# A change to a kernel

A Trainium2 kernel in raw Bass. Each change is traced through the code before it is run; then its result is given, and at the end why.

## The inputs

The reference program's inputs, by name, type and shape:

~~~text
x: float32 [3125, 256]
src: int32 [103125]
dst: int32 [103125]
edge_attr_2: float32 [103125, 2]
edge_type_16: int32 [103125]
L0_gnn_W_forward: float32 [64, 256]
L0_gnn_W_reverse: float32 [64, 256]
L0_gnn_attn_forward: float32 [1, 4, 64]
L1_gnn_W_self: float32 [256, 256]
L1_gnn_W_neigh: float32 [256, 256]
L2_gnn_Wf: float32 [16, 256, 256]
L2_gnn_Wb: float32 [16, 256, 256]
L2_gnn_loop_weight: float32 [256, 256]
L2_gnn_forward_bias: float32 [256]
L2_gnn_backward_bias: float32 [256]
L2_gnn_self_bias: float32 [256]
L3_gnn_W_P_w: float32 [256, 128]
L3_gnn_W_P_b: float32 [128]
L3_gnn_W_pos: float32 [1, 128]
L3_gnn_q1: float32 [128, 128]
L3_gnn_k1: float32 [128, 128]
L3_gnn_v1: float32 [128, 128]
L3_gnn_ln1_s: float32 [128]
L3_gnn_ln1_b: float32 [128]
L3_gnn_q2: float32 [128, 128]
L3_gnn_k2: float32 [128, 128]
L3_gnn_v2: float32 [128, 128]
L3_gnn_ln2_s: float32 [128]
L3_gnn_ln2_b: float32 [128]
L3_gnn_inv_w: float32 [128, 256]
L3_gnn_inv_b: float32 [256]
~~~

## The kernel

This version passes the check below. Parts that the changes do not touch are left out, as marked.

~~~python
import struct
from contextlib import ExitStack
import concourse.bass as bass
from concourse import mybir
def gnn_program(nc, x, src, dst, src_real, etype, attr, wf, wr, wft, wrt, attnt, w_self, w_neigh, rel_f, rel_b, loop_w,
                bias_f, bias_b, bias_self, wp, wp_b, w_pos, q1, k1, v1, ln1_s, ln1_b, q2, k2, v2, ln2_s, ln2_b,
                inv_w, inv_b, out, layers=4):
    f32, i32 = mybir.dt.float32, mybir.dt.int32
    ALU, ACT, AX = mybir.AluOpType, mybir.ActivationFunctionType, mybir.AxisListType
    P = 128
    N, C = 3125, 256
    NP = x.shape[0]
    NB = NP // P
    EP = src.shape[0]
    EC = EP // P
# ... lines 16 to 18 left out
    T = -(-(EC + NB) // (G * R)) * G * R
    NG = T // G
    TP = T + 1
    HEADS, F0 = 4, 64
    HEADS_DVE = 2
    ROW0 = F0 + HEADS
    MAXK = 32
# ... lines 26 to 33 left out
    SW = NCH * CHUNK
# ... lines 35 to 40 left out
    LOWEST = -3.4028234663852886e38
    NO_EDGE = struct.unpack("f", struct.pack("i", (1 << 29) | (1 << 11)))[0]
    ctx = ExitStack()
    with ctx:
        def sb(name, shape, dt=f32):
            return ctx.enter_context(nc.sbuf_tensor(name, shape, dt))
        def dram(name, shape):
            return nc.dram_tensor(name, shape, f32).ap()
        sems = {}
        def sem(name):
            if name not in sems:
                sems[name] = ctx.enter_context(nc.semaphore(name))
            return sems[name]
        def after(eng, name, value):
            if not (isinstance(value, int) and value <= 0):
                eng.wait_ge(sem(name), value)
# ... lines 57 to 67 left out
        x_sb = sb("x_sb", [P, NB * C])
# ... lines 69 to 74 left out
        msg = sb("msg", [P, R * G * 264])
        acc = sb("acc", [P, 6600])
        big1 = sb("big1", [P, NB * C])
        big2 = sb("big2", [P, NB * C])
        wring = sb("wring", [P, 2, 2, 512])
        xs = sb("xs", [P, 5, 256])
        xts = sb("xts", [P, 5, 256])
# ... lines 82 to 84 left out
        ident = sb("ident", [P, P])
# ... lines 86 to 94 left out
        small = sb("small", [P, 3 * 104])
        top8 = sb("top8", [P, 4, 8])
# ... lines 97 to 105 left out
        moments = sb("moments", [P, NB * 11])
        cols = sb("cols", [P, 8])
        ps = ctx.enter_context(nc.psum_tensor("ps", [P, 8, 512], f32))
# ... lines 109 to 113 left out
        table1 = dram("table1", [NP, C])
# ... lines 115 to 119 left out
        x3 = x_sb[:, :].rearrange("p (b c) -> p b c", c=C)
# ... lines 121 to 163 left out
        tab1 = acc[:, 0:5 * 512]
# ... lines 165 to 170 left out
        left = big2[:, 4 * EC:4 * EC + SW]
# ... lines 172 to 189 left out
        WP, WP_POS, LN1_S, LN1_B, LN2_S, LN2_B, EPS5, EPS6 = [cols[:, i:i + 1] for i in range(8)]
# ... lines 191 to 198 left out
        def bc(ap, shape):
            return ap.to_broadcast(shape)
        STAGES, AGAIN = ["e0", "e1", "e2f", "e2b", "e3a", "e3b"], "e0x"
        turn = {s: n for n, s in enumerate(STAGES)} | {AGAIN: 0}
# ... lines 203 to 230 left out
        def one_hot(dve, s, slots, words, n, h):
            loc = slots[:, bass.ds(n * (G * words), G * words)].rearrange("p (t w) -> p t w", w=words)[:, :, 2:3]
            nc.vector.tensor_tensor(onehot[:, h, :, :], bc(here[s].unsqueeze(1), [P, G, P]),
                                    bc(loc, [P, G, P]), ALU.is_equal).then_inc(sem(of(s, "tile_onehot")), 1)
# ... lines 235 to 239 left out
        def adder(dve, s, block, n, bank, width, whole=False):
            of_tile = tile_blocks(block, n, mybir.EngineType.DVE)
            def add(k):
# ... lines 243 to 246 left out
                nc.vector.tensor_tensor(acc[:, bass.ds(b * width, width)], acc[:, bass.ds(b * width, width)],
                                        ps[:, bank + k, 0:width], ALU.add).then_inc(sem(of(s, "tile_added")), 1)
# ... lines 249 to 257 left out
        def sum_pe(pe, s, width, loop=groups):
# ... lines 259 to 264 left out
        def sum_dve(dve, s, slots, words, block, width, loop=groups):
# ... lines 266 to 277 left out
        DENSE = {"d0": (x_sb, 256, 2 * ROW0), "d1": (x_sb, 256, 512)}
        first = {s: NB * n for n, s in enumerate(DENSE)}
        def blocks(eng, body):
            body(0)
            with eng.Fori(1, NB // 5) as it:
                body(it)
        def dense_act(act, s):
            src_sb, width, _ = DENSE[s]
            def stage_block(it, j):
                nc.scalar.activation(xs[:, j, 0:width], src_sb[:, bass.ds((5 * it + j) * width, width)],
                                     ACT.Copy).then_inc(sem("block_xs"), 1)
            def body(it, more=True):
                for j in range(5):
                    after(act, "block_out", first[s] + 5 * it + j - 4)
                    after(act, "block_tr", first[s] + 5 * it + j + 1)
                    nc.scalar.activation(xts[:, j, 0:width], ps[:, j % 2, 0:width], ACT.Copy)\
                        .then_inc(sem("block_xt"), 1)
                    if more:
                        stage_block(it + 1, j)
                if s == "d0":
                    for j in range(5):
                        after(act, "block_out", first[s] + 5 * it + j + 1)
                        nc.scalar.activation(
                            node_sc[:, bass.ds(5 * it + j, 1), :, :].rearrange("p b w a -> p (b w) a"),
                            ps[:, 2 + j, 0:2 * ROW0].rearrange("p (w c) -> p w c", w=2)[:, :, F0:ROW0], ACT.Copy)\
                            .then_inc(sem("d0_sc"), 1)
                        nc.scalar.activation(tab0[:, bass.ds((5 * it + j) * (2 * ROW0), 2 * ROW0)], ps[:, 2 + j, 0:2 * ROW0],
                                             ACT.Copy).then_inc(sem("block_ev"), 1)
            after(act, "block_tr", first[s])
            for j in range(5):
                stage_block(0, j)
            body(0)
            with act.Fori(1, NB // 5 - 1) as it:
                body(it)
            body(NB // 5 - 1, more=False)
        def dense_pe(pe, s, weights):
            _, width, wide = DENSE[s]
            kin = width // P
            def product(it, j):
                after(pe, "block_xt", first[s] + 5 * it + j + 1)
                after(pe, "block_ev", first[s] + 5 * it + j - 4)
                for k in range(kin):
                    last = nc.tensor.matmul(ps[:, 2 + j, 0:wide], xts[:, j, k * P:(k + 1) * P],
                                            weights[:, k, 0:wide], start=(k == 0), stop=(k == kin - 1))
                last.then_inc(sem("block_out"), 1)
            def body(it):
                for j in range(5):
                    after(pe, "block_xs", first[s] + 5 * it + j + 1)
                    after(pe, "block_xt", first[s] + 5 * it + j - (1 if j else 0))
                    for k in range(kin):
                        last = nc.tensor.transpose(ps[:, j % 2, k * P:(k + 1) * P], xs[:, j, k * P:(k + 1) * P],
                                                   ident[:, :])
                    last.then_inc(sem("block_tr"), 1)
                    if j:
                        product(it, j - 1)
                product(it, 4)
            blocks(pe, body)
        def table_store(sp, s, table, width, tab, whole):
            def body(it):
                after(sp, "block_ev", first[s] + 5 * it + 5)
                rows_of = tab[:, bass.ds(it * (5 * width), 5 * width)] if whole else tab[:, 0:5 * width]
# ... lines 339 to 345 stand in the diff
            r3_i = rec_d.bitcast(i32).rearrange("p (f w) -> p f w", w=KD)
            kbf, mask, scan, rank = scratch_gd
            dve.wait_ge(sem("gd_loaded"), 16 * 5)
            link(nc.vector.tensor_scalar(kb_i, key_i, 7, None, ALU.logical_shift_right))
            nc.vector.tensor_copy(r3[:, :, 3:5], attr_sb.rearrange("p (f w) -> p f w", w=2))
# ... lines 351 to 356 left out
        def count_bin(dve, b):
            kbf, mask, scan, rank = scratch_gd
            nc.vector.tensor_scalar(mask, kbf, iota[:, bass.ds(b, 1)], 0.0, ALU.is_equal, ALU.add,
                                    accum_out=cnt[:, bass.ds(b, 1)]).then_inc(sem("gd_count"), 1)
            dve.wait_ge(sem("gd_count"), b + 1)
        def rank_bin(dve, b, steps):
            kbf, mask, scan, rank = scratch_gd
            nc.vector.tensor_scalar(mask, kbf, iota[:, bass.ds(b, 1)], 0.0, ALU.is_equal, ALU.add,
                                    accum_out=cnt[:, bass.ds(b, 1)]).then_inc(steps, 1)
# ... lines 366 to 368 left out
            nc.vector.scalar_tensor_tensor(scan, scan, base[:, bass.ds(b, 1)], mask, ALU.add, ALU.mult).then_inc(steps, 1)
# ... lines 370 to 379 left out
        def sort_tiles(dve, link):
            dve.sem_inc(sem("sort_counted"), 1)
# ... lines 382 to 385 left out
            dve.sem_inc(sem("sort_tiles"), 1)
# ... lines 387 to 398 left out
            for half in range(2):
                part = slice(half * (T // 2), (half + 1) * (T // 2))
# ... lines 401 to 420 left out
        def pack_codes(dve, link):
# ... lines 422 to 429 left out
            dve.sem_inc(sem("gs_replaced"), 1)
        def top_of(dve, r, steps):
            after(dve, "gs_replaced", steps + 1)
            dve.nop(nofuse=True)
            nc.vector.max(top8[:, r, :], left).then_inc(sem("gs_top"), 1)
        def less_top(dve, r, steps):
            after(dve, "gs_top", steps + 1)
            dve.nop(nofuse=True)
            nc.vector.match_replace(left, top8[:, r, :], left, LOWEST).then_inc(sem("gs_replaced"), 1)
# ... lines 439 to 462 left out
        def code_tables(dve, link):
            dve.wait_ge(sem("sort_totals"), 2)
            whole_tiles(dve, ps[0:NB, 5, COLUMN:COLUMN + 1], 1, tend_i, tend, link)
            dve.sem_inc(sem("sort_tiles"), 1)
# ... lines 467 to 535 left out
        def all_max_dve(dve, name, out, link):
            dve.sem_inc(sem("all_max"), 1)
# ... lines 538 to 540 left out
            dve.sem_inc(sem("all_max_diag"), 1)
            dve.wait_ge(sem("all_max_all"), ALL_MAX[name])
            link(nc.vector.tensor_copy(out, ps[:, 7, P:P + HEADS]))
        def all_max_pe(pe, name):
            pe.wait_ge(sem("all_max"), ALL_MAX[name])
            nc.tensor.transpose(ps[0:HEADS, 7, 0:P], small[:, 0:HEADS], ident[:, :]).then_inc(sem("all_max_rows"), 1)
# ... lines 547 to 550 left out
        def e0_act(act, s):
# ... lines 552 to 569 left out
            def step(n, h, left):
                if left > 1:
                    reverse(n + 1, (h + 1) % R)
                exponents(n, h)
# ... lines 574 to 583 left out
        def e0_dve(dve, s):
# ... lines 585 to 591 left out
            def step(n, h):
# ... lines 593 to 614 left out
                nc.vector.tensor_tensor(sc0[:, h, :].rearrange("p (g a) -> p g a", a=HEADS), raw,
                                        bc(shift.unsqueeze(1), [P, G, HEADS]), ALU.subtract).then_inc(sem(of(s, "e0_scores")), 1)
                after(dve, of(s, "tile_sum"), G * (n - R + 1))
                places = bc(rec[:, :, 2:3], [P, G, P])
                heres = bc(iota[:, :].unsqueeze(1), [P, G, P])
                nc.vector.tensor_tensor(onehot[:, h, 0:G // 2, :], heres[:, 0:G // 2, :], places[:, 0:G // 2, :], ALU.is_equal)
                add(2)
                nc.vector.tensor_tensor(onehot[:, h, G // 2:G, :], heres[:, G // 2:G, :], places[:, G // 2:G, :], ALU.is_equal)\
# ... lines 623 to 627 left out
                add(3)
            def finish():
                weighted(NG - 1, (NG - 1) % R)
                add_tiles(dve, s, block_d, NG - 2, 0, W0)
                add_tiles(dve, s, block_d, NG - 1, G, W0)
# ... lines 633 to 664 stand in the diff
            return NB * NORMED[s] + value
        def per_block(s, value):
            return NB * STRETCH[s] + value
        def per_chunk(s, value):
            return len(CHUNKS) * NORMED[s] + value
        def slots_after(lag):
            steps = []
            for m in range(NB):
                steps.append(max(CHUNKS[CHUNK_OF[m]][1] - 1 + lag, steps[-1] + 1 if steps else 0))
            return {step: m for m, step in enumerate(steps)}
        chain = [0]
        def done(ins):
            chain[0] += 1
            ins.then_inc(sem("vector"), 1)
# ... lines 679 to 690 stand in the diff
        def mean_block(dve, s, m, stats):
            stat6, mean_var, _, _, _ = MOMENTS[s]
            after(dve, "vector", stats)
            nc.vector.bn_aggr(mean_var[:, m, :], stat6[:, m, :]).then_inc(sem(tr(s, "mean")), 1)
        def root_chunk(act, s, c, eps):
            a, b = CHUNKS[c]
            _, mean_var, std, _, _ = MOMENTS[s]
            after(act, tr(s, "mean"), per_norm(s, b))
            nc.scalar.activation(std[:, a:b], mean_var[:, a:b, 1], ACT.Sqrt, bias=eps).then_inc(sem(tr(s, "root")), 1)
        def scale_chunk(dve, s, c):
            a, b = CHUNKS[c]
            _, mean_var, std, rstd, shifted = MOMENTS[s]
            after(dve, tr(s, "root"), per_chunk(s, c + 1))
            link(nc.vector.reciprocal(rstd[:, a:b], std[:, a:b]))
            nc.vector.scalar_tensor_tensor(shifted[:, a:b], mean_var[:, a:b, 0], -1.0, rstd[:, a:b], ALU.mult, ALU.mult)\
                .then_inc(sem(tr(s, "scale")), 1)
        def norm_block(act, s, m, dst, src):
            _, _, _, rstd, shifted = MOMENTS[s]
            after(act, tr(s, "scale"), per_chunk(s, CHUNK_OF[m] + 1))
            nc.scalar.activation(dst, src, ACT.Identity, bias=shifted[:, m:m + 1], scale=rstd[:, m:m + 1])\
                .then_inc(sem(tr(s, "normed")), 1)
        def x_of(m):
            return x_sb[:, m * C:(m + 1) * C]
# ... lines 714 to 724 left out
        def kv_act(act, s, m):
            after(act, tr(s, "kv"), per_block(s, m + 1))
            nc.scalar.activation(kv_of(m), ps[:, KV_BANK[m % 2], 0:2 * D], ACT.Copy).then_inc(sem(tr(s, "tabled")), 1)
# ... lines 728 to 741 left out
        def project_out(dve, q, m, s):
# ... lines 743 to 750 left out
            nc.vector.tensor_tensor(
                projtab[:, slot, m % 5, :].rearrange("p (r c) -> p r c", r=2),
                ps[:, m % 5, :].rearrange("p (r c) -> p r c", r=2),
                bc(bias[:, 1, :].unsqueeze(1), [P, 2, C]), ALU.add).then_inc(sem("pf_ev"), 1)
# ... lines 755 to 760 left out
        def relate_dve(dve):
# ... lines 762 to 766 left out
            stats = {}
# ... lines 768 to 780 left out
        def relate_act(act):
            def turned(u):
                after(act, "xt_turned", u[-1] + 1)
                nc.scalar.activation(xt_all[:, :, u[0] * P:(u[-1] + 1) * P].rearrange("p k (i n) -> p i k n", n=P),
                                     ps[:, TURN_BANK[u[0] // 2 % 3], 0:len(u) * C].rearrange("p (i k n) -> p i k n", k=2, n=P),
                                     ACT.Copy).then_inc(sem("xt_all"), len(u))
# ... lines 787 to 793 left out
        def relate_pe(pe):
            def turn(m):
                after(pe, tr("t1", "normed"), per_norm("t1", m + 1))
                after(pe, "xt_all", m // 2 * 2 - 4)
                for k in range(2):
                    last = nc.tensor.transpose(ps[:, TURN_BANK[m // 2 % 3], (m % 2 * 2 + k) * P:(m % 2 * 2 + k + 1) * P],
                                               x_of(m)[:, k * P:(k + 1) * P], ident[:, :])
                last.then_inc(sem("xt_turned"), 1)
# ... lines 802 to 817 left out
        def self_act(act, m):
            after(act, "self_mm", m + 1)
            nc.scalar.activation(x_of(m), ps[:, SELF_BANK[m % 3], 0:C], ACT.Copy).then_inc(sem("self_out"), 1)
        def groups_then(eng, body, unit):
            ahead = -(-(NB + 2) // R) * R
# ... lines 823 to 831 left out
        def enter_dve(dve):
# ... lines 833 to 836 left out
            stats = {}
            both = big2[:, :].rearrange("p (h b d) -> p h b d", h=2, d=D)
            def take(m):
                after(dve, tr("t2", "q"), per_block("t2", m + 1))
                nc.vector.tensor_copy(both[:, :, m, :], ps[:, Q_BANK[m % 2], 0:2 * D].rearrange("p (h d) -> p h d", h=2))\
                    .then_inc(sem(tr("t2", "q_out")), 1)
            def biased(c):
                after(dve, tr("t2", "x_t"), per_block("t2", 5 * c + 5))
                part = x_sb[:, 5 * c * C:(5 * c + 5) * C].rearrange("p (b w) -> p b w", w=C)
# ... lines 846 to 861 left out
        def enter_act(act):
            def turned(m):
                after(act, tr("t2", "x_t"), per_block("t2", m + 1))
                after(act, "t2_p", m - 4)
                nc.scalar.activation(xts[:, m % 5, :], ps[:, XT_BANK[m % 2], 0:C], ACT.Copy).then_inc(sem("t2_xt"), 1)
            def embedded(m):
                after(act, "t2_p", m + 1)
                after(act, tr("t2", "kv"), per_block("t2", m - 4))
                nc.scalar.activation(embt_of(m), ps[:, ET_BANK[m % 2], 0:P], ACT.Identity, bias=WP)\
                    .then_inc(sem(tr("t2", "embt")), 1)
# ... lines 872 to 882 left out
        def enter_pe(pe):
            def turn(m):
                after(pe, tr("t2", "normed"), per_norm("t2", m + 1))
                after(pe, "t2_xt", m - 1)
                for k in range(2):
                    last = nc.tensor.transpose(ps[:, XT_BANK[m % 2], k * P:(k + 1) * P], x_of(m)[:, k * P:(k + 1) * P], ident[:, :])
                last.then_inc(sem(tr("t2", "x_t")), 1)
# ... lines 890 to 895 left out
            def project(m):
# ... lines 897 to 899 left out
                nc.tensor.matmul(ps[:, Q_BANK[m % 2], D:2 * D], embt_of(m), w_qkv["e3a"][:, 0:D], start=True, stop=True)\
                    .then_inc(sem(tr("t2", "q")), 1)
                after(pe, tr("t2", "tabled"), per_block("t2", m - 1))
                nc.tensor.matmul(ps[:, KV_BANK[m % 2], 0:2 * D], embt_of(m), w_qkv["e3a"][:, D:3 * D], start=True, stop=True)\
                    .then_inc(sem(tr("t2", "kv")), 1)
# ... lines 905 to 925 left out
        def between_dve(dve):
# ... lines 927 to 930 left out
            def scaled(c):
                part = emb3[:, 5 * c:5 * c + 5, :]
# ... lines 933 to 935 left out
            stats, shares = {}, {0: shares_chunk(dve, 0)}
# ... lines 937 to 968 left out
        def turn_emb(pe, s, m):
            after(pe, tr(s, "normed"), per_norm(s, m + 1))
            after(pe, tr(s, "embt"), per_block(s, m - 1))
            nc.tensor.transpose(ps[:, XT_BANK[m % 2], 0:P], emb_of(m), ident[:, :]).then_inc(sem(tr(s, "x_t")), 1)
# ... lines 973 to 980 left out
        def leave_dve(dve):
            s = "t4"
            stats, shares = {}, {0: shares_chunk(dve, 0)}
# ... lines 984 to 1002 left out
        def leave_act(act):
# ... lines 1004 to 1009 left out
            def summed(m):
                after(act, "t5_y", m + 1)
                nc.scalar.activation(x_of(m), ps[:, Y_BANK[m % 4], 0:C], ACT.Copy).then_inc(sem("t5_x"), 1)
# ... lines 1013 to 1051 left out
        def att_act(act, s):
# ... lines 1053 to 1062 left out
            def step(n, h, left):
                exponents(n, h)
                if left > 2:
                    transposed(n + 2, (h + 2) % R)
# ... lines 1067 to 1069 left out
        def att_pe(pe, s):
# ... lines 1071 to 1090 left out
            def step(n, h, left):
                if not isinstance(n, int) or n > 1:
                    sums(n - 2, (h - 2) % R)
                if left > 1:
                    queries(n + 1, (h + 1) % R)
                if left > 2:
                    transposes(n + 2, (h + 2) % R)
# ... lines 1098 to 1103 left out
        def att_dve(dve, s):
            start = NG * ATTENTIONS.index(s)
            def step(n, h, left):
                older = not isinstance(n, int) or n > 1
                add = adder(dve, s, block_s, n - 2, 4, W3) if older else lambda k: None
                after(dve, "att_q", start + n + 1)
                after(dve, f"rows_ready{h}", gathered(s, n, h))
                nc.vector.tensor_tensor(qk3[:, h, :, :], ps[:, 2 + h % 2, :].rearrange("p (g d) -> p g d", d=D),
                                        rows4[:, h, :, 0:D], ALU.mult).then_inc(sem("att_qk"), 1)
                add(0)
                dve.wait_ge(sem("att_qk"), start + n + 1)
                nc.vector.tensor_reduce(att[:, 0, :], qk3[:, h, :, :].rearrange("p g (a d) -> p (g a) d", d=HD),
                                        AX.X, ALU.add).then_inc(sem("att_red"), 1)
                add(1)
                dve.wait_ge(sem("att_red"), start + n + 1)
                after(dve, "att_p", start + n - 1)
                nc.vector.tensor_scalar(att[:, 1 + h % 2, :], att[:, 0, :], 10.0, -10.0, ALU.min, ALU.max)\
                    .then_inc(sem("att_att"), 1)
                if left > 2:
                    after(dve, "tile_sum", tiles0[s] + G * (n - R + 3))
                    one_hot(dve, s, slots_s, KS, n + 2, (h + 2) % R)
                add(2)
                if not isinstance(n, int) or n > 0:
                    weighted(n - 1, (h - 1) % R)
                add(3)
            def weighted(n, h):
                after(dve, "att_p", start + n + 1)
                nc.vector.tensor_tensor(
                    res3[:, h, :, 0:D].rearrange("p g (a d) -> p g a d", d=HD),
                    rows4[:, h, :, D:2 * D].rearrange("p g (a d) -> p g a d", d=HD),
                    bc(res3[:, h, :, D:W3].unsqueeze(3), [P, G, H3, HD]), ALU.mult).then_inc(sem("att_res"), 1)
# ... lines 1135 to 1142 left out
        def _(sp):
            def edges(a):
                return a.rearrange("(p f) -> p f", p=P)
            def weight(dst_ap, src_ap, name):
                sp.dma_start(dst_ap, src_ap).then_inc(sem(name), 16)
            weight(key_i, edges(dst), "gd_loaded")
            with nc.allow_non_contiguous_dma(reason="one word a partition, once"):
                weight(next_i, edges(dst)[1:P, 0:1], "gd_loaded")
            weight(other_i, edges(src_real), "gd_loaded")
            weight(etype_i, edges(etype), "gd_loaded")
            weight(attr_sb, attr.rearrange("(p f) w -> p (f w)", p=P), "gd_loaded")
            weight(first_src, src_real.rearrange("(a n) -> a n", a=1)[0:1, 0:1].partition_broadcast(P), "first_edge")
            weight(first_attr, attr[0:1, :].partition_broadcast(P), "first_edge")
            weight(x3, x.rearrange("(b p) c -> p b c", p=P), "x_loaded")
            for k in range(2):
                weight(wring[:, 0, k, 0:F0], wft[k * P:(k + 1) * P, :], "w_loaded")
                weight(wring[:, 0, k, ROW0:ROW0 + F0], wrt[k * P:(k + 1) * P, :], "w_loaded")
            weight(wring[0:F0, 1, 0, 0:C], wf, "w_loaded")
            weight(wring[0:F0, 1, 0, C:2 * C], wr, "w_loaded")
            weight(wring[0:F0, 1, 1, 0:HEADS], attnt, "w_loaded")
            sp.wait_ge(sem("fill"), 2)
            weight(codes.rearrange("r w -> (r w)")[0:T * P].rearrange("(p t) -> p t", p=P), slots_s[:, 0:T], "gs_filled")
            sp.wait_ge(sem("fill_edge"), 1)
            weight(recs_d[OFF:OFF + P * TP, :].rearrange("(p t) w -> p (t w)", p=P), slots_d[:, :], "gd_filled")
            weight(recs_d[EP:OFF, :].rearrange("(p t) w -> p (t w)", p=P), slots_d[:, 0:(OFF - EP) // P * KD], "gd_filled")
# ... lines 1168 to 1173 stand in the diff
            def records_load(n, h):
                after(sp, f"records_loaded{h}", (16 * G // R) * (n - h))
                _, starts = nc.values_load_multi_w_load_instructions(
                    tile_first[0:1, bass.ds(n * G, G)], engines=(mybir.EngineType.SP,), min_val=0, max_val=OFF + (T - 1) * P,
                    skip_runtime_bounds_check_because="128 * tile, less what blocks before fell short, or OFF more")
                for k in range(G):
                    sp.dma_start(slots_d[:, bass.ds((n * G + k) * KD, KD)], recs_d[bass.ds(starts[k], P), :])\
                        .then_inc(sem(f"records_loaded{h}"), 16)
# ... lines 1182 to 1194 stand in the diff
                def w_load(q, s):
                    for k in range(2):
                        for r in range(2):
                            sp.dma_start(wring[:, s, k, r * C:(r + 1) * C],
                                         rk[bass.ds(q * 2 + r, 1), k, :, :].rearrange("a p c -> p (a c)"))\
# ... lines 1200 to 1202 left out
                def pairs(q, s, more):
                    for g in range(NB // 5):
                        after(sp, "pf_ev", NB * q + 5 * g + 5)
                        for r in range(2):
                            sp.dma_start(table2f[bass.ds((q * 2 + r) * NP + g * 5 * P, 5 * P), :]
# ... lines 1208 to 1218 left out
                sp.wait_ge(sem("pf_done"), 1)
# ... lines 1220 to 1230 left out
                sp.wait_ge(sem("codes_turned"), 1)
# ... lines 1232 to 1243 left out
            if layers > 3:
# ... lines 1245 to 1260 left out
                def table_rows(s, table):
                    for c in range(NB // 5):
                        after(sp, tr(s, "tabled"), per_block(s, 5 * c + 5))
                        sp.dma_start(table[5 * c * P:(5 * c + 5) * P, :].rearrange("(j p) w -> p j w", p=P),
                                     big1[:, 5 * c * 2 * D:(5 * c + 5) * 2 * D].rearrange("p (j w) -> p j w", w=2 * D))\
                            .then_inc(sem("table_stored"), 16)
# ... lines 1267 to 1274 left out
                sp.dma_start(out[full * P:N, :], x_sb[0:N - full * P, full * C:(full + 1) * C]).then_inc(sem("out_stored"), 16)
                sp.wait_ge(sem("out_stored"), 16 * (NB // 5 + 1))
        @block_.gpsimd
        def _(pool):
            pool.iota(iota_i[:, :], [[1, P]], base=0, channel_multiplier=0).then_inc(sem("iota"), 1)
            pool.iota(iota_t_i, [[1, T]], base=0, channel_multiplier=0).then_inc(sem("iota"), 1)
            pool.memset(ident[:, :], 0.0).then_inc(sem("consts"), 1)
# ... lines 1282 to 1299 left out
            pool.sem_inc(sem("gd_scattered"), 1)
# ... lines 1301 to 1303 left out
            pool.wait_ge(sem("table_stored"), TABLE_STORED["d0"])
            gather_loop(pool, "e0", table0, 2 * ROW0, sd_i, KD, 0, rows_scored(pool, "e0"))
            pool.wait_ge(sem("e0_known"), 1)
            once_more = nc.gpsimd.value_load(again[0:1, 0:1])
            with pool.If(once_more != 0):
                gather_loop(pool, AGAIN, table0, 2 * ROW0, sd_i, KD, 0, rows_scored(pool, AGAIN))
            if layers > 1:
# ... lines 1311 to 1317 stand in the diff
                pool.nop(nofuse=True)
                place_codes(pool)
            if layers > 2:
                for s in range(2):
                    pool.wait_ge(sem(f"pf_stored{s}"), 32 * PAIRS * (NB // 5) // 2)
# ... lines 1323 to 1327 left out
            if layers > 3:
                clear_sums(pool, "t2_x")
                pool.wait_ge(sem("table_stored"), TABLE_STORED["t2"])
                gather_loop(pool, "e3a", table3[0], 2 * D, ss_i, KS, 0, rows_weighted(pool, "e3a"))
                clear_sums(pool, "att_emb")
                pool.wait_ge(sem("table_stored"), TABLE_STORED["t3"])
                gather_loop(pool, "e3b", table3[1], 2 * D, ss_i, KS, 0, rows_weighted(pool, "e3b"))
        @block_.scalar
        def _(act):
            act.wait_ge(sem("w0_scores"), 1)
            for k in range(2):
                nc.scalar.activation(wring[:, 0, k, F0:ROW0], ps[:, 2, k * HEADS:(k + 1) * HEADS], ACT.Copy)
                last = nc.scalar.activation(wring[:, 0, k, ROW0 + F0:2 * ROW0], ps[:, 2, (2 + k) * HEADS:(3 + k) * HEADS], ACT.Copy)
            last.then_inc(sem("w0_done"), 1)
            act.wait_ge(sem("x_loaded"), 16)
            dense_act(act, "d0")
            e0_act(act, "e0")
            act.wait_ge(sem("e0_known"), 1)
            once_more = nc.scalar.value_load(again[0:1, 0:1])
            with act.If(once_more != 0):
# ... lines 1348 to 1357 stand in the diff
                    if q == PAIRS // 2:
                        after(act, "pb_mm", m * PAIRS)
                        nc.scalar.activation(xts[:, 0, :].rearrange("p (k n) -> p k n", k=2), xt_all[:, :, bass.ds(m * P, P)],
                                             ACT.Copy).then_inc(sem("pb_xt"), 1)
                groups_beside(act, lambda n, h: None, pb_xt)
                act.wait_ge(sem("loop_loaded"), 16 * 3)
                nc.scalar.activation(w_loop, w_loop, ACT.Copy, scale=2.0).then_inc(sem("loop_twice"), 1)
                for m in range(NB):
                    self_act(act, m)
            if layers > 3:
                act.wait_ge(sem("w_loaded"), W_LOADED["t2"])
# ... lines 1369 to 1371 left out
                between_act(act)
                att_act(act, "e3b")
                leave_act(act)
        @block_.vector
        def _(dve):
# ... lines 1377 to 1382 stand in the diff
            link(nc.vector.tensor_copy(sd3_i[:, :, 0:1], bc(first_src.unsqueeze(1), [P, TP, 1])))
            link(nc.vector.tensor_copy(sd3[:, :, 3:5], bc(first_attr.unsqueeze(1), [P, TP, 2])))
            dve.sem_inc(sem("fill_edge"), 1)
            kbf = scratch_gd[0]
# ... lines 1387 to 1406 left out
            dve.sem_inc(sem("gd_known"), 1)
# ... lines 1408 to 1413 left out
            dve.sem_inc(sem("gd_done"), 1)
# ... lines 1415 to 1417 left out
            dve.sem_inc(sem("attr_ranged"), 1)
# ... lines 1419 to 1424 left out
            part = [small[:, 32 + 100 * w:32 + 100 * w + NB * HEADS].rearrange("p (b a) -> p b a", a=HEADS) for w in range(2)]
# ... lines 1426 to 1435 left out
            step, finish = e0_dve(dve, "e0")
            groups(dve, step)
            finish()
            link(nc.vector.tensor_reduce(small[:, 0:HEADS], max0[:, :].rearrange("p (g a) -> p a g", a=HEADS), AX.X, ALU.max))
            all_max_dve(dve, "top", under, link)
            link(nc.vector.tensor_reduce(small[:, 8:9], under, AX.X, ALU.min))
            link(nc.vector.tensor_scalar(again[0:1, 0:1], small[0:1, 8:9], -FAR, None, ALU.is_lt))
            dve.sem_inc(sem("e0_known"), 1)
            once_more = nc.vector.value_load(again[0:1, 0:1])
            with dve.If(once_more != 0):
                nc.vector.memset(acc[:, :], 0.0).then_inc(sem("again_ready"), 1)
                nc.vector.tensor_tensor(shift, shift, under, ALU.add).then_inc(sem("again_ready"), 1)
                dve.wait_ge(sem("again_ready"), 2)
                nc.vector.memset(under, 0.0).then_inc(sem("again_ready"), 1)
                dve.wait_ge(sem("again_ready"), 3)
                step, finish = e0_dve(dve, AGAIN)
# ... lines 1452 to 1457 stand in the diff
            link(nc.vector.tensor_scalar(eps0, eps0, 1e-10, None, ALU.mult))
# ... lines 1459 to 1499 stand in the diff
                    return None
                def group(n, h, begin=plain, end=plain):
                    later = not isinstance(n, int) or n > 0
                    if later:
# ... lines 1504 to 1532 left out
                for k in range(NSG // 8):
                    steps = 3 * SORT_IT + k
                    group(n, n % R, lambda n: top_of(dve, 0, steps), lambda n: less_top(dve, 0, steps))
                    nc.vector.tensor_copy(singles[:, k * 8:k * 8 + 8], top8[:, 0, :]).then_inc(sem("gs_kept"), 1)
# ... lines 1537 to 1549 left out
                dve.sem_inc(sem("sort_counted"), 1)
# ... lines 1551 to 1563 left out
                dve.sem_inc(sem("gs_rows"), 1)
                group(COUNTED + 7, (COUNTED + 7) % R)
                code_rows(dve, bin_s, eq_s, tab_s, iota[:, 0:NSG], look_s, pos_s, junk_s, to_s, NSG, link)
                dve.sem_inc(sem("gs_rows"), 1)
# ... lines 1568 to 1584 left out
            if layers > 2:
# ... lines 1586 to 1597 left out
                dve.sem_inc(sem("pf_done"), 1)
# ... lines 1599 to 1611 left out
                def pb_out(m, q):
                    after(dve, "pb_mm", m * PAIRS + q + 1)
                    after(dve, f"pb_stored{q % 4}", m * (16 * PAIRS // 4) + 16 * (q // 4))
                    nc.vector.tensor_tensor(
                        pb_ring[:, q % 4, :].rearrange("p (r c) -> p r c", r=2),
                        ps[:, 4 + q % 4, :].rearrange("p (r c) -> p r c", r=2),
                        bc(bias[:, 1, :].unsqueeze(1), [P, 2, C]), ALU.add).then_inc(sem("pb_ev"), 1)
# ... lines 1619 to 1628 left out
                dve.sem_inc(sem("e2f_done"), 1)
                sum_dve(dve, "e2b", slots_s, KS, block_s, C + 1)
                dve.wait_ge(sem("w_loaded"), W_LOADED["t2"])
                link(nc.vector.tensor_tensor(WP, WP, WP_POS, ALU.add))
                dve.sem_inc(sem("cols_ready"), 1)
# ... lines 1634 to 1646 left out
        def _(pe):
            pe.wait_ge(sem("consts"), 6)
            pe.wait_ge(sem("w_loaded"), W_LOADED["d0"])
            for d in range(2):
                for k in range(2):
                    last = nc.tensor.matmul(ps[:, 2, (2 * d + k) * HEADS:(2 * d + k + 1) * HEADS],
                                            wring[0:F0, 1, 0, d * C + k * P:d * C + (k + 1) * P],
                                            wring[0:F0, 1, 1, 0:HEADS], start=True, stop=True)
            last.then_inc(sem("w0_scores"), 1)
            pe.wait_ge(sem("w0_done"), 1)
            dense_pe(pe, "d0", wring[:, 0, :, :])
            pe.wait_ge(sem("block_ev"), first["d0"] + NB)
# ... lines 1659 to 1661 left out
            groups(pe, e0_sums(pe, "e0"))
            all_max_pe(pe, "top")
            pe.wait_ge(sem("e0_known"), 1)
            once_more = nc.tensor.value_load(again[0:1, 0:1])
            with pe.If(once_more != 0):
# ... lines 1667 to 1673 stand in the diff
                    for n in range(R):
                        body(n, n)
                    for i in range(1, COUNTED // R):
                        for h in range(R):
                            body(i * R + h, h)
# ... lines 1679 to 1726 left out
            if layers > 3:
                pe.wait_ge(sem("w_loaded"), W_LOADED["t2"])
                enter_pe(pe)
                pe.wait_ge(sem(tr("t2", "q_out")), per_block("t2", NB))
                pe.wait_ge(sem(tr("t2", "tabled")), per_block("t2", NB))
                att_pe(pe, "e3a")
                between_pe(pe)
                pe.wait_ge(sem(tr("t3", "q_out")), per_block("t3", NB))
                pe.wait_ge(sem(tr("t3", "tabled")), per_block("t3", NB))
                att_pe(pe, "e3b")
                leave_pe(pe)
def kernel(x, src, dst, edge_attr_2, edge_type_16, L0_gnn_W_forward, L0_gnn_W_reverse, L0_gnn_attn_forward,
# ... lines 1739 to 1753 left out
    ins = {name: nc.dram_tensor(f"in_{name}", a.shape, mybir.dt.from_np(a.dtype), kind="ExternalInput").ap()
# ... lines 1755 to 1777 left out
~~~

## The check

Each version is built for the chip and then run in the instruction-level simulator with its race detector on. The run must end, and the outputs must be finite and agree with the reference within bounds. A version can fail by a data race, a semaphore race, a deadlock, NaN or inf, wrong values, a read of memory that it has not written, or a refusal by the build. The simulator fills memory that was never written with NaN and refuses most reads of bytes that still belong to an earlier tile.

## Change 1, to the kernel above

~~~diff
--- before.py
+++ after.py
@@ -339,7 +339,8 @@
                 sp.dma_start(table[bass.ds(it * (5 * P), 5 * P), :].rearrange("(j p) w -> p j w", p=P),
                              rows_of.rearrange("p (j w) -> p j w", w=width)).then_inc(sem("table_stored"), 16)
             blocks(sp, body)
-        TABLE_STORED = {s: 16 * (NB // 5) * (n + 1) for n, s in enumerate(["d0", "d1", "t2", "t3"])}
+        TABLE_STORED = {s: 16 * (NB // 5) * (n + 1) for n, s in enumerate(["d0", "t2", "t3"])}
+        TOP_STORED = [16 * len(range(h, NB // 5, 2)) for h in range(2)]
         W_LOADED = {"d0": 16 * 7, "d1": 16 * (7 + 4), "t2": 16 * (7 + 4 + 2 + 6 + 1 + 3 + 6)}
         def sort_keys(dve, link):
             r3 = rec_d.rearrange("p (f w) -> p f w", w=KD)
@@ -633,32 +634,12 @@
                 dve.wait_ge(sem(of(s, "tile_added")), T)
                 dve.wait_ge(sem(of(s, "e0_max")), NG // R)
             return step, finish
-        NORMS = {s: n + 1 for n, s in enumerate(["n0"])}
-        def norm_act(act, s):
-            act.wait_ge(sem("norm_var"), NORMS[s])
-            nc.scalar.activation(small[:, 32:32 + NB], small[:, 0:NB], ACT.Sqrt).then_inc(sem("norm_std"), 1)
-        def norm_dve(dve, s, y, width, eps, link, scratch=big1):
-            stats = scratch[:, 0:NB * 6].rearrange("p (b w) -> p b w", w=6)
-            mean_var = scratch[:, NB * 6:NB * 8].rearrange("p (b w) -> p b w", w=2)
-            for b in range(NB):
-                last = nc.vector.bn_stats(stats[:, b, :], y[:, b, :])
-            link(last)
-            for b in range(NB):
-                last = nc.vector.bn_aggr(mean_var[:, b, :], stats[:, b, :])
-            link(last)
-            nc.vector.tensor_scalar(small[:, 0:NB], mean_var[:, :, 1], eps, None, ALU.add).then_inc(sem("norm_var"), 1)
-            dve.wait_ge(sem("norm_std"), NORMS[s])
-            link(nc.vector.reciprocal(small[:, 96:96 + NB], small[:, 32:32 + NB]))
-            for b in range(NB):
-                last = nc.vector.tensor_scalar(y[:, b, :], y[:, b, :], mean_var[:, b, 0:1], small[:, 96 + b:97 + b],
-                                               ALU.subtract, ALU.mult)
-            link(last)
         CHUNKS = [(0, 2), (2, 5), (5, 10), (10, 15), (15, 20), (20, 25)]
         CHUNK_OF = [c for c, (a, b) in enumerate(CHUNKS) for _ in range(a, b)]
         STARTS = {a: c for c, (a, b) in enumerate(CHUNKS)}
         LASTS = {b - 1: c for c, (a, b) in enumerate(CHUNKS)}
         STRETCH = {"t2": 0, "t3": 1, "t4": 2}
-        NORMED = {"t1": 0, "t2": 1, "t3": 2, "t4": 3, "t5": 0}
+        NORMED = {"t0": 0, "t1": 1, "t2": 2, "t3": 3, "t4": 4, "t5": 0}
         def tr(s, name):
             return ("t5_" if s == "t5" else "t_") + name
         def per_norm(s, value):
@@ -679,12 +660,91 @@
             return chain[0]
         def link(ins):
             nc.vector.wait_ge(sem("vector"), done(ins))
+        OUT_BANKS = 6
+        def out_bank(m):
+            return 2 + m % OUT_BANKS
+        def first_norm_dve(dve, o0, den, link):
+            for c, (a, b) in enumerate(CHUNKS):
+                part, x_part = o0[:, a:b, :], x3[:, a:b, :]
+                link(nc.vector.tensor_tensor(part.rearrange("p b (a f) -> p b a f", f=F0), part.rearrange("p b (a f) -> p b a f", f=F0),
+                                             bc(den[:, a:b, :].unsqueeze(3), [P, b - a, HEADS, F0]), ALU.mult))
+                link(nc.vector.tensor_tensor(x_part, x_part, part, ALU.add))
+                stats = [stats_block("t0", m, x_of(m)) for m in range(a, b)]
+                if c > 0:
+                    scale_chunk(dve, "t0", c - 1)
+                for m in range(a, b):
+                    mean_block(dve, "t0", m, stats[m - a])
+            scale_chunk(dve, "t0", len(CHUNKS) - 1)
+        def top_rows_dve(dve):
+            ops = [0]
+            def step(ins):
+                ins.then_inc(sem("d1_top"), 1)
+                ops[0] += 1
+                return ops[0]
+            for i in range(0, NB, 2):
+                pair = range(i, min(i + 2, NB))
+                left, last = {}, {}
+                for m in pair:
+                    after(dve, "d1_out", m + 1)
+                    nc.vector.tensor_tensor(x_of(m), x_of(m), ps[:, out_bank(m), 0:C], ALU.add)
+                    left[m] = ps[:, out_bank(m), C:2 * C]
+                for r in range(MAXK // 8):
+                    work = {m: msg[:, (m % 2 * 2 + r % 2) * C:(m % 2 * 2 + r % 2 + 1) * C] for m in pair}
+                    for m in pair:
+                        after(dve, "d1_top", last.get(m, 0))
+                        dve.nop(nofuse=True)
+                        last[m] = step(nc.vector.max(top8[:, m % 2 * 2 + r % 2, :], left[m]))
+                    for m in pair:
+                        after(dve, "d1_top", last[m])
+                        dve.nop(nofuse=True)
+                        last[m] = step(nc.vector.match_replace(work[m], top8[:, m % 2 * 2 + r % 2, :], left[m], LOWEST))
+                        left[m] = work[m]
+                for m in pair:
+                    after(dve, "d1_top", last[m])
+                    if m // 5 > 1 and m % 5 < 2:
+                        after(dve, f"top_stored{m // 5 % 2}", 16 * (m // 10))
+                    nc.vector.scalar_tensor_tensor(tab1[:, m % 10 * C:(m % 10 + 1) * C], left[m], LOWEST,
+                                                   ps[:, out_bank(m), C:2 * C], ALU.is_equal, ALU.mult).then_inc(sem("block_ev"), 1)
+        def top_rows_act(act):
+            def turned(m):
+                after(act, "d1_turned", m + 1)
+                after(act, "d1_out", m - 4)
+                nc.scalar.activation(xts[:, m % 5, :], ps[:, m % 2, 0:C], ACT.Copy).then_inc(sem("d1_xt"), 1)
+            ahead = {1: (0, 1), 2: (2, 3), 3: (4,)}
+            for c, (a, b) in enumerate(CHUNKS):
+                root_chunk(act, "t0", c, EPS5)
+                for m in range(a, b):
+                    norm_block(act, "t0", m, x_of(m), x_of(m))
+                for m in ahead.get(c, ()):
+                    turned(m)
+            for m in range(5, NB):
+                turned(m)
+        def top_rows_pe(pe):
+            def turn(m):
+                after(pe, tr("t0", "normed"), per_norm("t0", m + 1))
+                after(pe, "d1_xt", m - 1)
+                for k in range(2):
+                    last = nc.tensor.transpose(ps[:, m % 2, k * P:(k + 1) * P], x_of(m)[:, k * P:(k + 1) * P], ident[:, :])
+                last.then_inc(sem("d1_turned"), 1)
+            def product(m):
+                after(pe, "d1_xt", m + 1)
+                if m >= OUT_BANKS:
+                    after(pe, "block_ev", first["d1"] + m - OUT_BANKS + 1)
+                for k in range(2):
+                    last = nc.tensor.matmul(ps[:, out_bank(m), :], xts[:, m % 5, k * P:(k + 1) * P], wring[:, 0, k, :],
+                                            start=(k == 0), stop=(k == 1))
+                last.then_inc(sem("d1_out"), 1)
+            for m in range(NB + 1):
+                if m < NB:
+                    turn(m)
+                if m > 0:
+                    product(m - 1)
         SLOT2, SLOT3 = slots_after(3), slots_after(2)
         STEPS2, STEPS3 = max(SLOT2) + 4, max(SLOT3) + 4
         def moments_in(store):
             return (store[:, 0:NB * 6].rearrange("p (b w) -> p b w", w=6), store[:, NB * 6:NB * 8].rearrange("p (b w) -> p b w", w=2),
                     store[:, NB * 8:NB * 9], store[:, NB * 9:NB * 10], store[:, NB * 10:NB * 11])
-        MOMENTS = {"t1": moments_in(moments), "t2": moments_in(moments), "t3": moments_in(moments), "t4": moments_in(moments), "t5": moments_in(big1)}
+        MOMENTS = {"t0": moments_in(moments), "t1": moments_in(moments), "t2": moments_in(moments), "t3": moments_in(moments), "t4": moments_in(moments), "t5": moments_in(big1)}
         def stats_block(s, m, src):
             stat6, _, _, _, _ = MOMENTS[s]
             return done(nc.vector.bn_stats(stat6[:, m, :], src))
@@ -1168,6 +1228,9 @@
             sp.wait_ge(sem("gd_records"), 1)
             weight(recs_d[0:EP, :].rearrange("(p f) w -> p (f w)", p=P), rec_d, "gd_recorded")
             table_store(sp, "d0", table0, 2 * ROW0, tab0, True)
+            for k in range(2):
+                weight(wring[:, 0, k, 0:C], w_self[k * P:(k + 1) * P, :], "w_loaded")
+                weight(wring[:, 0, k, C:2 * C], w_neigh[k * P:(k + 1) * P, :], "w_loaded")
             sp.wait_ge(sem("gd_filled"), 32)
             sp.wait_ge(sem("gd_recorded"), 16)
             sp.wait_ge(sem("gd_scattered"), 1)
@@ -1182,13 +1245,14 @@
             groups(sp, records_load)
             if layers > 1:
                 sp.wait_ge(sem("e0_done"), 1)
-                for k in range(2):
-                    weight(wring[:, 0, k, 0:C], w_self[k * P:(k + 1) * P, :], "w_loaded")
-                    weight(wring[:, 0, k, C:2 * C], w_neigh[k * P:(k + 1) * P, :], "w_loaded")
                 weight(src_i, edges(src), "gs_loaded")
                 weight(dst_i, edges(dst), "gs_loaded")
                 weight(et_i, edges(etype), "gs_loaded")
-                table_store(sp, "d1", table1, C, tab1, False)
+                for c in range(NB // 5):
+                    after(sp, "block_ev", first["d1"] + 5 * c + 5)
+                    sp.dma_start(table1[5 * c * P:(5 * c + 5) * P, :].rearrange("(j p) w -> p j w", p=P),
+                                 tab1[:, c % 2 * 5 * C:(c % 2 + 1) * 5 * C].rearrange("p (j w) -> p j w", w=C))\
+                        .then_inc(sem(f"top_stored{c % 2}"), 16)
             if layers > 2:
                 weight(bias[:, 1, :], bias_f.rearrange("(a n) -> a n", a=1).partition_broadcast(P), "pf_bias")
                 rk = rel_f.rearrange("r (k p) c -> r k p c", p=P)
@@ -1311,7 +1375,8 @@
                 pool.wait_ge(sem("e0_done"), 1)
                 pool.iota(to_c, [[P, NCH]], base=TRASH_C // CHUNK, channel_multiplier=1).then_inc(sem("gs_trash"), 1)
                 pool.iota(to_s, [[P, NSG]], base=TRASH_S, channel_multiplier=1).then_inc(sem("gs_trash"), 1)
-                pool.wait_ge(sem("table_stored"), TABLE_STORED["d1"])
+                for h in range(2):
+                    pool.wait_ge(sem(f"top_stored{h}"), TOP_STORED[h])
                 gather_loop(pool, "e1", table1, C, sd_i, KD, 0, rows_summed(pool, "e1"))
                 pool.wait_ge(sem("gs_filled"), 16)
                 pool.wait_ge(sem("gs_rows"), 2)
@@ -1348,10 +1413,8 @@
                 e0_act(act, AGAIN)
             act.wait_ge(sem("e0_under"), 1)
             nc.scalar.activation(eps0, under, ACT.Exp).then_inc(sem("e0_eps"), 1)
-            norm_act(act, "n0")
             if layers > 1:
-                act.wait_ge(sem("e0_done"), 1)
-                dense_act(act, "d1")
+                top_rows_act(act)
             if layers > 2:
                 relate_act(act)
                 def pb_xt(m, q):
@@ -1377,6 +1440,8 @@
             dve.wait_ge(sem("iota"), 2)
             link(nc.vector.tensor_copy(iota[:, :], iota_i[:, :]))
             dve.wait_ge(sem("consts"), 6)
+            nc.vector.memset(EPS5, 1e-5)
+            nc.vector.memset(EPS6, 1e-6)
             sort_keys(dve, link)
             dve.wait_ge(sem("fill"), 2)
             dve.wait_ge(sem("first_edge"), 32)
@@ -1452,6 +1517,7 @@
                 groups(dve, step)
                 finish()
             dve.sem_inc(sem("e0_under"), 1)
+            dve.sem_inc(sem("e0_done"), 1)
             a0 = acc[:, 0:NB * W0].rearrange("p (b w) -> p b w", w=W0)
             den = small[:, 128:128 + NB * HEADS].rearrange("p (b a) -> p b a", a=HEADS)
             dve.wait_ge(sem("e0_eps"), 1)
@@ -1459,41 +1525,15 @@
             link(nc.vector.tensor_tensor(den, a0[:, :, HEADS * F0:W0], bc(eps0.unsqueeze(1), [P, NB, HEADS]), ALU.add))
             link(nc.vector.reciprocal(den, den))
             o0 = a0[:, :, 0:HEADS * F0]
-            link(nc.vector.tensor_tensor(o0.rearrange("p b (a f) -> p b a f", f=F0), o0.rearrange("p b (a f) -> p b a f", f=F0),
-                                         bc(den.unsqueeze(3), [P, NB, HEADS, F0]), ALU.mult))
-            link(nc.vector.tensor_tensor(x3, x3, o0, ALU.add))
-            norm_dve(dve, "n0", x3, C, 1e-5, link, big2)
-            dve.sem_inc(sem("e0_done"), 1)
+            first_norm_dve(dve, o0, den, link)
             deg = small[:, 128:128 + NB]
             if layers > 1:
-                def d1(it):
-                    for j in range(5):
-                        i = 5 * it + j
-                        hn = ps[:, 2 + j, C:2 * C]
-                        x_b = x_sb[:, bass.ds(i * C, C)]
-                        work = [msg[:, j * 512:j * 512 + C], msg[:, j * 512 + C:j * 512 + 2 * C]]
-                        after(dve, "block_out", first["d1"] + i + 1)
-                        nc.vector.tensor_tensor(x_b, x_b, ps[:, 2 + j, 0:C], ALU.add)
-                        left = hn
-                        for r in range(MAXK // 8):
-                            nc.vector.max(top8[:, r, :], left).then_inc(sem("d1_top"), 1)
-                            dve.wait_ge(sem("d1_top"), 8 * i + 2 * r + 1)
-                            dve.nop(nofuse=True)
-                            nc.vector.match_replace(work[r % 2], top8[:, r, :], left, LOWEST).then_inc(sem("d1_top"), 1)
-                            dve.wait_ge(sem("d1_top"), 8 * i + 2 * r + 2)
-                            dve.nop(nofuse=True)
-                            left = work[r % 2]
-                        if j == 0:
-                            after(dve, "table_stored", TABLE_STORED["d0"] + 16 * it)
-                        nc.vector.scalar_tensor_tensor(tab1[:, j * C:(j + 1) * C], left, LOWEST, hn, ALU.is_equal, ALU.mult)\
-                            .then_inc(sem("block_ev"), 1)
-                blocks(dve, d1)
+                top_rows_dve(dve)
                 dve.wait_ge(sem("block_ev"), first["d1"] + NB)
                 nc.vector.memset(rows[:, :, C:C + 1], 1.0).then_inc(sem("ones_col"), 1)
                 link(nc.vector.tensor_copy(here_sum, iota[:, :]))
-                link(nc.vector.memset(EPS5, 1e-5))
-                link(nc.vector.memset(EPS6, 1e-6))
-                dve.wait_ge(sem("table_stored"), TABLE_STORED["d1"])
+                for h in range(2):
+                    dve.wait_ge(sem(f"top_stored{h}"), TOP_STORED[h])
                 link(nc.vector.memset(acc[:, :], 0.0))
                 pack_codes(dve, link)
                 def plain(n):
@@ -1667,7 +1707,7 @@
                 groups(pe, e0_sums(pe, AGAIN))
             if layers > 1:
                 pe.wait_ge(sem("w_loaded"), W_LOADED["d1"])
-                dense_pe(pe, "d1", wring[:, 0, :, :])
+                top_rows_pe(pe)
                 pe.wait_ge(sem("ones_col"), 1)
                 def e1_groups(eng, body):
                     assert COUNTED % R == 0
~~~

### Trace

1. The hunks, in order.
- `TABLE_STORED` loses "d1"; `TOP_STORED` is new.
- `norm_act`, `norm_dve` and sems `norm_var`, `norm_std` go. "t0" enters `NORMED`, so t1 to t4 shift by one.
- New `first_norm_dve`, `top_rows_dve/act/pe`: `acc`, `x_sb`, `moments`, `msg`, `top8`, `xts`, PSUM banks 0-1 (turns) and 2-7 (outputs); sems `d1_out`, `d1_turned`, `d1_xt`, `top_stored0/1`.
- `MOMENTS` gains "t0" in `moments`.
- SP: the w_self/w_neigh loads into `wring[:, 0]` move up behind the d0 table store; the d1 store is unrolled over two halves of `tab1`.
- Pool and DVE wait on `top_stored{h}`.
- ACT drops `norm_act`, its `e0_done` wait and `dense_act("d1")`.
- DVE sets EPS5/EPS6 at the start and raises `e0_done` before the norm.
- PE calls `top_rows_pe`.

2. Stored counts. NB is 25 (the chunks end at 25). `table_stored` now gets 5 DMAs each from d0, t2, t3, so thresholds 80, 160, 240 match the new enumerate. `TOP_STORED` is 16*len(0,2,4) = 48 and 16*len(1,3) = 32, matching five stores on alternating semaphores. Every printed use of `TABLE_STORED["d1"]` is replaced.

3. Does the early weight load overwrite weights the d0 product still reads? `table_store(sp, "d0", ...)` ends on `block_ev` >= 25. Each such increment is an ACT evacuation behind `after(act, "block_out", ...)`, so all 25 d0 products are complete before the new DMAs issue. The earlier ACT writes to `wring[:, 0, k, F0:ROW0]` precede `w0_done`, on which PE waited. Counts: 4 + 3 = 7 loads, then 4, so 176 is exactly `W_LOADED["d1"]`; PE's wait for 112 cannot be met by the later four, since they follow PE's d0 work. Closed.

4. `e0_done` now precedes the norm. It releases the loads of `src_i`, `dst_i`, `et_i` and Pool's iota into `to_c`, `to_s`. The old norm used `big2` as scratch; the new one uses `moments`, `acc`, `x_sb` and `small`. `left = big2[:, 4 * EC:...]` suggests the edge words sit in big2, but the declarations of `src_i` and `to_c` are left out. Is e0 finished at that point? The increment follows the `e0_known` value load or, in the branch, `finish()` with its `tile_added` and `e0_max` waits. DVE has taken every PE sum, so the gathers and exponents feeding them are over. What runs beside the loads includes the exp from `under` to `eps0`, and DVE on `a0`, `den`, `x3`, `moments`. No printed alias conflicts. Part of this rests on left-out lines.

5. EPS5. `nc.vector.memset(EPS5, 1e-5)` carries no semaphore. ACT first reads it in `root_chunk`, behind `t_mean`, raised by a DVE `bn_aggr` much later on the same strict FIFO, after many linked instructions with waits. `cols` is its own tensor and the memset touches column 6 only. Closed.

6. First norm, by hand. c=0, blocks 0-1: `link` on the multiply and on the add, two `bn_stats` through `done`, then `mean_block` waits `vector` for its own count. `t_mean` = 2. ACT `root_chunk(0)` waits per_norm("t0", 2) = 2; `t_root` = 1. DVE c=1: stats for blocks 2-4, then `scale_chunk(0)` waits root 1, links the reciprocal and raises `t_scale` = 1. ACT norms blocks 0, 1 in place; DVE's reads of those x blocks finished before their `t_mean`. The last trip is `scale_chunk(5)` after the loop, root 6. DVE never waits on a root whose ACT predecessors need a later scale: root c follows norms c-1, which need scale c-1, already issued. Totals: 25, 6, 6, 25, so t1 starts at offsets 25 and 6. This agrees with `NORMED["t1"] = 1`.

7. Can ACT's early `turned` calls stall the norm? After chunk 1 (normed = 5), turned(0) needs `d1_turned` 1; PE turn(0) needs normed 1. turned(1) needs turn(1), with d1_xt >= 0. PE then runs product(0) (xt 1) and turn(2) (xt 1, normed 3). After chunk 2: turned(2), turned(3); turn(3) needs xt 2 and product(1) xt 2. After chunk 3: turned(4); turn(4) needs xt 3. PE's weights come from SP loads that precede everything here. No cycle.

8. Banks and rings. Turn bank m%2: `after(pe, "d1_xt", m - 1)` means turned(m-2) is done. `xts[:, m % 5]`: `d1_out` >= m-4 means product(m-5) is done. Output bank 2+m%6: product(6) waits `block_ev` 25+6-6+1 = 26, the STT of block 0; product(24) waits 44, block 18's STT, the same bank 2. The unsignalled x add reading that bank precedes the STT on DVE's FIFO, with waits between. Does e0 still hold banks 0-7? PE's first turn follows `normed`, which follows `finish()` and the linked read of bank 7. Different engines are never in one bank unordered, so the page on PSUM collisions in the Trainium skill is respected.

9. Does block 6 deadlock DVE against PE? Pair (6,7) needs d1_out 8; products 6 and 7 need `block_ev` 26 and 27, raised by pair (0,1). Pair (24): product(24) needs block 18, earlier. turned(m) needs d1_out m-4, behind it. Closed.

10. Top-8 rounds. Pair (0,1), r=0: max m0 → 1, max m1 → 2; replace m0 waits 1 → 3, m1 waits 2 → 4. r=1: max waits 3 and 4, reading `work`. Slots: m0 uses top8 0/1 and msg pieces 0/1; m1 uses 2/3. At r=2 the piece and slot of r=0 return: their last reads were by the round-1 replace (piece) and round-0 replace (slot), waited on before. The final `left` is piece 1 or 3, waited by `after(dve, "d1_top", last[m])`. The next pair's round 0 writes pieces 0/2, last read by the round-3 replace, also waited. All increments come from DVE in order. msg use is 1024 columns against 2560 formerly.

11. One PSUM input per DVE instruction? The add has x (SBUF) and ps; the STT has `left` (msg) and ps; round 0's max and replace have ps with top8 in SBUF. This satisfies the Trainium skill's PSUM page, which allows VectorE one PSUM tensor input.

12. tab1 ring: 10*256 = 2560 = 5*512 columns of `acc`. DVE's reads of o0 there end in links. m=10 waits top_stored0 >= 16 (store 0); m=15 waits top_stored1 >= 16; m=20 waits top_stored0 >= 32 (stores 0, 2). Store 2 cannot issue before store 0 landed, since `block_ev` 40 needs m=10's wait, so two DMAs never fill one count together. Final memset of `acc` waits 48 and 32; Pool's gather too. Closed.

13. x_of(m) updates: DVE adds after `d1_out` m+1, behind PE's transpose of that block, itself behind ACT's norm. The old `block_out` waits vanish with their increments; `block_ev` keeps 25 DVE increments after ACT's 25, and SP's later wring reuse still follows its wait for 50.

14. Weighing: the riskiest accesses are the early loads behind `e0_done`, whose destinations are partly left out, and the `wring` prefetch, closed by `block_ev` 25. The banks close with `after(pe, "block_ev", first["d1"] + m - OUT_BANKS + 1)`. No fault found; the forecast is a pass.

Verdict before the run: it passes the check (chance of passing: 82 in 100).

### Result

The version passed the check. It also gave the right result on a Trainium2 chip.

## Why change 1 passed

A near version failed with a semaphore race:

~~~text
SemaphoreRace: DVE (I-66497) waits for semaphore $111 table_stored >= 96, which can be met by SP (I-6349) (incremented it to 96) and also by SP (I-6351) (incremented it to 112): on hardware the wait may pass after either.
~~~

From that version to this one:

~~~diff
--- before.py
+++ after.py
@@ -340,5 +340,6 @@
                              rows_of.rearrange("p (j w) -> p j w", w=width)).then_inc(sem("table_stored"), 16)
             blocks(sp, body)
-        TABLE_STORED = {s: 16 * (NB // 5) * (n + 1) for n, s in enumerate(["d0", "d1", "t2", "t3"])}
+        TABLE_STORED = {s: 16 * (NB // 5) * (n + 1) for n, s in enumerate(["d0", "t2", "t3"])}
+        TOP_STORED = [16 * len(range(h, NB // 5, 2)) for h in range(2)]
         W_LOADED = {"d0": 16 * 7, "d1": 16 * (7 + 4), "t2": 16 * (7 + 4 + 2 + 6 + 1 + 3 + 6)}
         def sort_keys(dve, link):
@@ -702,5 +703,5 @@
                     after(dve, "d1_top", last[m])
                     if m // 5 > 1 and m % 5 < 2:
-                        after(dve, "table_stored", TABLE_STORED["d0"] + 16 * (m // 5 - 1))
+                        after(dve, f"top_stored{m // 5 % 2}", 16 * (m // 10))
                     nc.vector.scalar_tensor_tensor(tab1[:, m % 10 * C:(m % 10 + 1) * C], left[m], LOWEST,
                                                    ps[:, out_bank(m), C:2 * C], ALU.is_equal, ALU.mult).then_inc(sem("block_ev"), 1)
@@ -1252,5 +1253,5 @@
                     sp.dma_start(table1[5 * c * P:(5 * c + 5) * P, :].rearrange("(j p) w -> p j w", p=P),
                                  tab1[:, c % 2 * 5 * C:(c % 2 + 1) * 5 * C].rearrange("p (j w) -> p j w", w=C))\
-                        .then_inc(sem("table_stored"), 16)
+                        .then_inc(sem(f"top_stored{c % 2}"), 16)
             if layers > 2:
                 weight(bias[:, 1, :], bias_f.rearrange("(a n) -> a n", a=1).partition_broadcast(P), "pf_bias")
@@ -1375,5 +1376,6 @@
                 pool.iota(to_c, [[P, NCH]], base=TRASH_C // CHUNK, channel_multiplier=1).then_inc(sem("gs_trash"), 1)
                 pool.iota(to_s, [[P, NSG]], base=TRASH_S, channel_multiplier=1).then_inc(sem("gs_trash"), 1)
-                pool.wait_ge(sem("table_stored"), TABLE_STORED["d1"])
+                for h in range(2):
+                    pool.wait_ge(sem(f"top_stored{h}"), TOP_STORED[h])
                 gather_loop(pool, "e1", table1, C, sd_i, KD, 0, rows_summed(pool, "e1"))
                 pool.wait_ge(sem("gs_filled"), 16)
@@ -1531,5 +1533,6 @@
                 nc.vector.memset(rows[:, :, C:C + 1], 1.0).then_inc(sem("ones_col"), 1)
                 link(nc.vector.tensor_copy(here_sum, iota[:, :]))
-                dve.wait_ge(sem("table_stored"), TABLE_STORED["d1"])
+                for h in range(2):
+                    dve.wait_ge(sem(f"top_stored{h}"), TOP_STORED[h])
                 link(nc.vector.memset(acc[:, :], 0.0))
                 pack_codes(dve, link)
~~~

The place that could most easily have broken is the two-half ring `tab1`. SP issues store c after `after(sp, "block_ev", first["d1"] + 5 * c + 5)` and never waits for store c-1 to land, so stores 0 and 1 can be in flight together. A DMA completion count shared by both cannot say which one landed.

The near version did share it. `.then_inc(sem("table_stored"), 16)` served every store, and block 10 waited for 80 + 16 * (2 - 1) = 96. That is the message's `table_stored >= 96`, met by the increment to 96 (likely store 0) or the one to 112 (likely store 1). DVE could then overwrite a half still being read.

Now `sem(f"top_stored{c % 2}")` counts each half apart. Block 10 waits for 16 on half 0, block 15 for 16 on half 1, block 20 for 32 on half 0. Store 2 needs `block_ev` 40, which lies behind block 10's wait, so each half has one store in flight at most.

The deciding rule comes from the message: a wait must not be one that either of two increments in flight together can meet. The Trainium skill's DMA page advises one semaphore per in-flight slot. The original kernel had one half, and its wait before each refill kept one store in flight. The chip run of this version was also right.

The trace in hindsight. The forecast was right. Step 12 decided it: it found that store 2 cannot issue before store 0 landed, "so two DMAs never fill one count together", which rules out exactly the near version's fault. Step 2's totals of 48 and 32 recount correctly, as do 26 and 44 in step 8 and 176 in step 3.

Step 4 rested on left-out declarations of `src_i`, `dst_i`, `et_i`, `to_c` and `to_s`; the pass settles for the simulator that the earlier `e0_done` brings no harmful overlap. Step 14 ranked the early loads and `wring` as riskiest and did not name the store semaphores, although step 12 had closed them.

To carry over. When a store loop gains a second buffer half, check whether two stores can be in flight on one semaphore while a wait counts only one of them; if so, give each half its own count and confirm that its next store is ordered after the wait for its last one, or after that last one has landed.
